# A change to a kernel

A Trainium2 kernel in Tile for eight cores. Each change is traced through the code before it is run; then its result is given, and at the end why.

## The inputs

From the reference program:

~~~python
kernel_name = 'mk_macaron_d1_jaxref_r2_6da5e8'
~~~

The reference program's inputs, by name, type and shape, before any split over the cores:

~~~text
L0_attn_x: bfloat16 [8, 1024, 512]
L0_attn_Wq: bfloat16 [512, 512]
L0_attn_bq: bfloat16 [512]
L0_attn_Wk: bfloat16 [512, 512]
L0_attn_bk: bfloat16 [512]
L0_attn_Wv: bfloat16 [512, 512]
L0_attn_bv: bfloat16 [512]
L0_attn_Wo: bfloat16 [512, 512]
L0_attn_bo: bfloat16 [512]
L0_ffn_w_router: bfloat16 [512, 32]
L0_ffn_w_gate: bfloat16 [32, 512, 512]
L0_ffn_w_up: bfloat16 [32, 512, 512]
L0_ffn_w_down: bfloat16 [32, 512, 512]
~~~

## The kernel

This version passes the check below. Parts that the changes do not touch are left out, as marked.

~~~python
import numpy as np
import concourse.bass as bass
import concourse.tile as tile
from concourse import mybir, replica_groups
from concourse.replica_groups import CoreAddress
F32 = mybir.dt.float32
F16 = mybir.dt.float16
BF16 = mybir.dt.bfloat16
I32 = mybir.dt.int32
U32 = mybir.dt.uint32
ALU = mybir.AluOpType
ACT = mybir.ActivationFunctionType
AX = mybir.AxisListType
GROUPS = [list(range(8))]
T, D, E, C = 8192, 512, 32, 320
MS = 108
CS = 3 * MS
EPS = 1e-5
def input_shard_spec():
    ax = ("core_a", "core_b", "hbm")
    return {
        "L0_ffn_w_gate": (ax, None, None),
        "L0_ffn_w_up": (ax, None, None),
        "L0_ffn_w_down": (ax, None, None),
    }
def _consts():
# ... lines 27 to 32 left out
    f32 = np.concatenate(
        [
            np.tile(e - 64.0, (128, 1)),
            np.tile((e % 4) * 8 * CS + (e // 4) * CS, (128, 1)),
# ... lines 37 to 43 left out
    f16 = np.concatenate(
        [
# ... lines 46 to 48 left out
            np.tile(slot, (128, 1)),
            tid1,
            tid2,
            np.tile(e - 64.0, (128, 8)),
# ... lines 53 to 62 left out
    ang = np.tile(fr, (8, 1))
    rope = np.stack([np.cos(ang), np.sin(ang)], 1).astype(np.float16)
    return f32, f16, sel, mask.astype(np.float16), rope
def kernel(tc, ins, outs):
# ... lines 67 to 69 left out
    xflat = x_in.rearrange("b t d -> (b t) d") if hasattr(x_in, "rearrange") else x_in[:, :, :].rearrange("b t d -> (b t) d")
# ... lines 71 to 74 left out
    with ExitStack() as st:
        cp = st.enter_context(tc.tile_pool(name="const", bufs=1))
        wp = st.enter_context(tc.tile_pool(name="wts", bufs=1))
        big = st.enter_context(tc.tile_pool(name="big", bufs=1))
        xpool = st.enter_context(tc.tile_pool(name="xpool", bufs=1))
        lnp = st.enter_context(tc.tile_pool(name="lnp", bufs=3))
        x0 = big.tile([128, 8, D], BF16, name="x0")
# ... lines 82 to 86 left out
        kf16 = cp.tile([128, cf16.shape[1]], F16, name="kf16")
        nc.scalar.dma_start(out=kf16[:], in_=nc.inline_tensor(cf16, name="kf16c")[:, :])
        wr = cp.tile([128, 4, E], BF16, name="wr")
        nc.scalar.dma_start(out=wr[:], in_=ins["L0_ffn_w_router"][:, :].rearrange("(k p) e -> p k e", p=128))
        kf32 = cp.tile([128, 64], F32, name="kf32")
        nc.scalar.dma_start(out=kf32[:], in_=nc.inline_tensor(cf32, name="kf32c")[:, :])
        ksel = cp.tile([32, 8], F16, name="ksel")
        nc.scalar.dma_start(out=ksel[:], in_=nc.inline_tensor(csel, name="kselc")[:, :])
        kmask = cp.tile([8, 128], F16, name="kmask")
# ... lines 96 to 99 left out
        U, ones, ident = kf16[:, 0:128], kf16[:, 128:256], kf16[:, 256:384]
# ... lines 101 to 103 left out
        eio = kf16[:, o : o + 256].rearrange("p (j e) -> p j e", e=E)
        perm = kf16[:, o + 256 : o + 384]
        rbase = kf32[:, 32:64].unsqueeze(1).to_broadcast([128, 8, 32])
        wg = wp.tile([128, 4, 4, D], BF16, name="wg")
        wu = wp.tile([128, 4, 4, D], BF16, name="wu")
        wd = wp.tile([128, 4, 4, D], BF16, name="wd")
        def load_expert(a, w, n):
            nc.sync.dma_start(
                out=w[:, a, :, :], in_=ins[f"L0_ffn_w_{n}"][a, :, :].rearrange("(k p) f -> p k f", p=128)
            )
# ... lines 114 to 116 left out
        wnat = xpool.tile([128, 4, 4, D], BF16, name="x2")
        identb = cp.tile([128, 128], BF16, name="identb")
        bqk = cp.tile([128, 3, 4], BF16, name="bqk")
        brow = cp.tile([128, 2, D], BF16, name="brow")
        cossin = cp.tile([128, 2, 1024], F16, name="cossin")
        bqkf = cp.tile([128, 3, 4], F32, name="bqkf")
        epst = cp.tile([128, 1], F32, name="epst")
        nc.vector.memset(epst[:], EPS)
        wT = {n: wp.tile([128, 4, D], BF16, name=f"wT{n}") for n in ("q", "k", "v", "o")}
        def late_loads(after):
            for a in range(2, 4):
                for w, n in ((wg, "gate"), (wu, "up"), (wd, "down")):
                    after(w[0:1, a, 0, 0:1])
                    load_expert(a, w, n)
            for i, n in enumerate(("q", "k", "v", "o")):
                after(wnat[0:1, i, 0, 0:1])
                nc.sync.dma_start(
                    out=wnat[:, i, :, :], in_=ins[f"L0_attn_W{n}"][:, :].rearrange("(k p) d -> p k d", p=128)
                )
            after(identb[0:1, 0:1])
            nc.sync.dma_start(
                out=identb[:], in_=nc.inline_tensor(np.eye(128).astype(ml_dtypes.bfloat16), name="identbc")[:, :]
            )
            after(cossin[0:1, 0, 0:1])
            nc.sync.dma_start(out=cossin[:], in_=nc.inline_tensor(crope, name="ropec")[:, :, :])
            after(brow[0:1, 1, 0:1])
            nc.sync.dma_start(out=brow[:, 1, :], in_=ins["L0_attn_bo"][:].unsqueeze(0).to_broadcast([128, D]))
            for i, n in enumerate(("bq", "bk", "bv")):
                after(bqk[0:1, i, 0:1])
                nc.sync.dma_start(out=bqk[:, i, :], in_=ins[f"L0_attn_{n}"][:].rearrange("(k p) -> p k", p=128))
        def prep_weights(pp):
            for i, n in enumerate(("v", "k", "q", "o")):
                for kd in range(4):
                    pt = pp.tile([128, D], BF16, name="ptr")
                    for ko in range(4):
                        nc.tensor.transpose(
                            pt[:, 128 * ko : 128 * ko + 128],
                            wnat[:, "qkvo".index(n), ko, 128 * kd : 128 * kd + 128],
                            identb[:],
                        )
                    eng = nc.vector.tensor_copy if kd % 2 else nc.scalar.copy
                    eng(out=wT[n][:, kd, :], in_=pt[:])
            nc.vector.tensor_copy(out=bqkf[:], in_=bqk[:])
        def stats(src, n, rows, tagp):
            st6 = lnp.tile([128, n, 6], F32, name=f"st6{tagp}")
            mv = lnp.tile([128, n, 2], F32, name=f"mv{tagp}")
            for i in range(n):
                nc.vector.bn_stats(out=st6[:rows, i, :], in_=src(i))
            for i in range(n):
                nc.vector.bn_aggr(out=mv[:rows, i, :], in_=st6[:rows, i, :])
            return mv
        def rstd_act(mv, n, rows, tagp):
            y = lnp.tile([128, n], F32, name=f"ly{tagp}")
            nc.scalar.activation(out=y[:rows], in_=mv[:rows, :, 1], func=ACT.Sqrt, bias=epst[:rows, 0:1], scale=1.0)
            nc.vector.reciprocal(out=y[:rows], in_=y[:rows])
            return y
        def rstd_dve(mv, n, rows, tagp):
            v = lnp.tile([128, n], F32, name=f"lv{tagp}")
            y = lnp.tile([128, n], F32, name=f"ly{tagp}")
            t = lnp.tile([128, n], F32, name=f"lt{tagp}")
            w = lnp.tile([128, n], F32, name=f"lw{tagp}")
# ... lines 178 to 195 left out
            return y
        def norm_dve(src, dst, n, rows, mv, y):
            for i in range(n):
                nc.vector.tensor_scalar(
                    out=dst(i),
                    in0=src(i),
                    scalar1=mv[:rows, i, 0:1],
                    scalar2=y[:rows, i : i + 1],
                    op0=ALU.subtract,
                    op1=ALU.mult,
                )
        def norm_act(src, dst, n, rows, mv, y, tagp):
            nb = lnp.tile([128, n], F32, name=f"nb{tagp}")
# ... lines 209 to 219 left out
        def transpose_tiles(pp, src, n, rows, dst, col):
            for i in range(n):
                pt = pp.tile([128, 4, 128], F16, name="ptr")
                for k in range(4):
                    nc.tensor.transpose(
                        pt[:, k, :rows], src[:rows, i, 128 * k : 128 * k + 128], ident[:rows, :rows]
                    )
                eng = nc.scalar.copy if i % 2 == 0 else nc.vector.tensor_copy
                eng(out=dst[:, :, col(i) : col(i) + rows], in_=pt[:, :, :rows])
        ytab = [nc.dram_tensor(f"ytab{l}", [4 * 8 * CS, D], BF16) for l in range(2)]
        xall = nc.dram_tensor("xall", [T, D], F16)
        mg = st.enter_context(tc.tile_pool(name="mg", bufs=1))
        def route_a(l, sp, lg, cnt, flag):
            m = sp.tile([128, 8], F32, name=f"mx{l}")
            nc.vector.tensor_reduce(out=m[:], in_=lg, axis=AX.X, op=ALU.max)
            mb = m[:].unsqueeze(2).to_broadcast([128, 8, E])
            eq = sp.tile([128, 8, E], F16, name=f"eq{l}")
            nc.vector.tensor_tensor(out=eq[:], in0=lg, in1=mb, op=ALU.is_equal)
            t1 = sp.tile([128, 8, E], F16, name=f"t1{l}")
            nc.vector.tensor_tensor(out=t1[:], in0=eq[:], in1=eio, op=ALU.mult)
            idx = sp.tile([128, 8], F16, name=f"idx{l}")
            nc.vector.tensor_reduce(out=idx[:], in_=t1[:], axis=AX.X, op=ALU.min)
            OH = sp.tile([128, 8, E], F16, name=f"OH{l}")
            nc.vector.tensor_tensor(
                out=OH[:], in0=eio, in1=idx[:].unsqueeze(2).to_broadcast([128, 8, E]), op=ALU.is_equal
            )
            return m, OH
        def counts(l, sp, OH, pc):
            for j in range(8):
                nc.tensor.matmul(
                    pc[0:1, 0:E], lhsT=ones[:, 0:1], rhs=OH[:, j, :], start=(j == 0), stop=(j == 7)
                )
            cnt = sp.tile([1, E], F16, name=f"cnt{l}")
            nc.vector.tensor_copy(out=cnt[:], in_=pc[0:1, 0:E])
            call = sp.tile([8, E], F16, name=f"call{l}")
            with tc.collective(replica_groups=GROUPS, shared_outs=[call[:]], sems=1) as cc:
                inc = cc.remote_dma_broadcast_einops(
                    call[:], cnt[:], remote_sem=cc.sems[0], repeat="R p f -> S (R p) f"
                )
                cc.wait_inc(cc.sems[0], inc, acquire=[call[:]])
            return call
        def moe(l, logits, gather_src, extra, tail):
            with ExitStack() as ms:
                sp = ms.enter_context(tc.tile_pool(name=f"m{l}", bufs=1))
                hp = ms.enter_context(tc.tile_pool(name=f"h{l}", bufs=2))
                pp = ms.enter_context(
                    tc.tile_pool(name=f"mp{l}", bufs=2, space=bass.MemoryType.PSUM, reuse_waits="tile")
                )
                def bank(name):
                    return pp.tile([128, 512], F32, name=name)
                lg = logits(sp, pp, bank)
                m, OH = route_a(l, sp, lg, None, None)
                call = counts(l, sp, OH, bank("up"))
                if l == 1:
                    send_xn(3)
                mb = m[:].unsqueeze(2).to_broadcast([128, 8, E])
                OHf = OH[:].rearrange("p j e -> p (j e)")
                prb = bank("yp")
                pr = prb[:, 0:256]
                nc.tensor.matmul(pr, lhsT=U, rhs=OHf, start=True, stop=False)
                for s in range(1, 8):
                    nc.tensor.matmul(
                        prb[:, s * E : 256], lhsT=ones, rhs=OHf[:, : (8 - s) * E], start=False, stop=False
                    )
                nc.tensor.matmul(
# ... lines 285 to 290 left out
                LT = sp.tile([128, 8, E], F16, name=f"LT{l}")
# ... lines 292 to 294 left out
                t2 = sp.tile([128, 8, E], F32, name=f"t2{l}")
# ... lines 296 to 298 left out
                pos = sp.tile([128, 8], F32, name=f"pos{l}")
                nc.vector.tensor_reduce(out=pos[:], in_=t2[:], axis=AX.X, op=ALU.add)
                OP = sp.tile([128, 8, CS], F16, name=f"OP{l}")
# ... lines 302 to 309 left out
                tab = sp.tile([32, CS], F16, name=f"tab{l}")
                nc.vector.tensor_copy(out=tab[:], in_=ptab[0:32, 0:CS])
                tin = sp.tile([32, CS], F16, name=f"tin{l}")
                with tc.collective(replica_groups=GROUPS, shared_outs=[tin[:]], sems=1) as cc:
                    inc = cc.remote_dma_broadcast_einops(
                        tin[:], tab[:], remote_sem=cc.sems[0], rearrange="R (S a) f -> S (R a) f"
                    )
                    cc.wait_inc(cc.sems[0], inc, acquire=[tin[:]])
                ind = sp.tile([32, CS], F16, name=f"ind{l}")
                nc.vector.tensor_scalar(out=ind[:], in0=tin[:], scalar1=1.0, scalar2=None, op0=ALU.min)
# ... lines 320 to 325 left out
                gi = sp.tile([128, 3, 4], I32, name=f"gi{l}")
# ... lines 327 to 329 left out
                xg = sp.tile([128, 12, D], gather_src.dtype, name=f"xg{l}")
                for a in range(4):
                    for i in range(3):
                        last = nc.gpsimd.indirect_dma_start(
                            out=xg[:MS, 3 * a + i, :],
                            out_offset=None,
                            in_=gather_src,
                            in_offset=bass.IndirectOffsetOnAxis(ap=gi[:MS, i, a : a + 1], axis=0),
                        )
                with tc.issue_after(last.ins):
                    extra(pp, xg)
                L = sp.tile([128, 8, E], F32, name=f"L{l}")
                nc.vector.tensor_tensor(out=L[:], in0=lg, in1=mb, op=ALU.subtract)
                gate = mg.tile([128, 8], F32, name="gate")
                acc = sp.tile([128, 8], F32, name=f"acc{l}")
                nc.vector.tensor_scalar(
                    out=acc[:], in0=pos[:], scalar1=float(C), scalar2=0.5, op0=ALU.is_lt, op1=ALU.mult
                )
                nc.vector.tensor_tensor(out=t2[:], in0=OH[:], in1=rbase, op=ALU.mult)
                rowf = sp.tile([128, 8], F32, name=f"rowf{l}")
                nc.vector.tensor_reduce(out=rowf[:], in_=t2[:], axis=AX.X, op=ALU.add)
                posc = sp.tile([128, 8], F32, name=f"posc{l}")
# ... lines 352 to 355 left out
                rowi = mg.tile([128, 8], I32, name="rowi")
                nc.vector.tensor_copy(out=rowi[:], in_=rowf[:])
                yv = ytab[l][:, :].rearrange("(a r p i) d -> a r p (i d)", a=4, r=8, i=3)
                for a in range(4):
                    if l == 0:
                        xgn = hp.tile([128, 3, D], F16, name="xgn")
# ... lines 362 to 368 left out
                    xT = hp.tile([128, 4, CS], F16, name="xT")
                    transpose_tiles(pp, xgn, 3, MS, xT, lambda i: MS * i)
                    hT = hp.tile([128, 4, CS], BF16, name="hT")
                    for mf in range(4):
# ... lines 373 to 383 left out
                        sg = hp.tile([128, CS], BF16, name="sg")
                        nc.scalar.activation(out=sg[:], in_=gp[:, 0:CS], func=ACT.Silu)
                        nc.vector.tensor_tensor(out=hT[:, mf, :], in0=up[:, 0:CS], in1=sg[:], op=ALU.mult)
                    yS = hp.tile([128, 3, D], BF16, name="yS")
# ... lines 388 to 400 left out
                    with tc.collective(replica_groups=GROUPS, shared_outs=[yv[a]], sems=1) as cc:
                        inc = cc.remote_dma_broadcast_einops(
                            yv[a], ysrc, remote_sem=cc.sems[0], repeat="R p f -> S R p f"
                        )
                        cc.wait_inc(cc.sems[0], inc, acquire=[yv[a]])
                with tc.issue_after(lastmm.ins), tc.issue_after(lastev.ins):
                    nc.scalar.activation(out=L[:], in_=L[:], func=ACT.Exp)
# ... lines 408 to 411 left out
            return gate, rowi
        def gather_y(l, gy, rowi, j):
            return nc.gpsimd.indirect_dma_start(
                out=gy[:, j, :],
                out_offset=None,
                in_=ytab[l][:, :],
                in_offset=bass.IndirectOffsetOnAxis(ap=rowi[:, j : j + 1], axis=0),
            )
        x1 = big.tile([128, 8, D], F32, name="x1")
        xn = big.tile([128, 8, D], F16, name="xn")
        def logits0(sp, pp, bank):
# ... lines 423 to 431 left out
            xnT = sp.tile([128, 4, 1024], F16, name="xnT")
            lg = bank("gp")[:, 0:256].rearrange("p (j e) -> p j e", e=E)
            transpose_tiles(pp, xn, 8, 128, xnT, lambda i: 128 * i)
            for j in range(8):
                for k in range(4):
                    nc.tensor.matmul(
                        lg[:, j, :],
                        lhsT=xnT[:, k, 128 * j : 128 * j + 128],
                        rhs=wr[:, k, :],
                        start=(k == 0),
                        stop=(k == 3),
                    )
            return lg
        def add_half_norm(dst, src):
            for j in range(8):
                xh = lnp.tile([128, D], F16, name="xh")
                nc.vector.tensor_scalar(out=xh[:], in0=xn[:, j, :], scalar1=0.5, scalar2=None, op0=ALU.mult)
                nc.gpsimd.tensor_tensor(out=dst[:, j, :], in0=xh[:], in1=src[:, j, :], op=ALU.add)
        def extra0(pp, xg):
            late_loads(lambda ap: nc.gpsimd.tensor_copy(out=ap, in_=xg[0:1, 11, 0:1]))
            add_half_norm(x1, x0)
        def tail0(pp):
            prep_weights(pp)
            dummy = lnp.tile([128, 1], F32, name="dummy")
            nc.scalar.activation(out=dummy[:], in_=epst[:], func=ACT.Sqrt)
        gate, rowi = moe(0, logits0, xflat, extra0, tail0)
        gy = mg.tile([128, 8, D], BF16, name="gy")
        xa = big.tile([128, 8, D], F16, name="x0")
        PEO = {mybir.EngineType.PE, mybir.EngineType.Activation}
        xav = xall[:, :].rearrange("(r q p j) d -> q r p (j d)", r=8, q=4, p=128)
        sc = 1.0 / float(np.sqrt(32.0))
        x2 = xpool.tile([128, 8, D], F32, name="x2")
        lgS = big.tile([128, 8, E], F32, name="lgS")
        with ExitStack() as as_:
            ap_ = as_.enter_context(tc.tile_pool(name="att", bufs=1, reuse_waits="tile"))
            wk = as_.enter_context(tc.tile_pool(name="attw", bufs=3, reuse_waits="tile"))
            xaT = ap_.tile([128, 4, 1024], F16, name="xaT")
            qT = ap_.tile([128, 4, 1024], F16, name="qT")
            kT = ap_.tile([128, 4, 1024], F16, name="kT")
            v = ap_.tile([128, 8, D], F16, name="v")
            oT = ap_.tile([128, 4, 1024], F16, name="oT")
            cneg = ap_.tile([128, 1], F32, name="cneg")
            with tc.tile_pool(name="pq1", bufs=2, space=bass.MemoryType.PSUM, reuse_waits="tile") as pp:
                mvs, rss, pms = {}, {}, {}
                for j in range(8):
                    gather_y(0, gy, rowi, j)
                with tc.manual_schedule(engines=PEO | {mybir.EngineType.DVE}):
                    for jj in range(12):
                        if jj < 8:
# ... lines 481 to 490 left out
                            y = rss[j] = lnp.tile([128, 1], F32, name="lyb")
# ... lines 492 to 503 left out
                        if 3 <= jj < 11:
                            j = jj - 3
                            pms[j] = pm = pp.tile([128, 512], F32, name="pm")
# ... lines 507 to 517 left out
                def qk(n, dst, bi, g, h):
                    cs = slice(512 * h, 512 * h + 512)
                    pm = pp.tile([128, 512], F32, name="pm")
                    for k in range(4):
                        nc.tensor.matmul(
                            pm[:],
                            lhsT=wT[n][:, k, 128 * g : 128 * g + 128],
                            rhs=xaT[:, k, cs],
                            start=(k == 0),
                            stop=(k == 3),
                        )
                    q0 = wk.tile([128, 512], F16, name="q0")
                    nc.scalar.activation(
                        out=q0[:], in_=pm[:], func=ACT.Identity, bias=bqkf[:, bi, g : g + 1], scale=1.0
                    )
                    pr = pp.tile([128, 512], F32, name="pr")
                    nc.tensor.matmul(pr[:], lhsT=perm, rhs=q0[:], start=True, stop=True)
                    ta = wk.tile([128, 512], F16, name="ta")
                    tb = wk.tile([128, 512], F16, name="tb")
                    nc.gpsimd.tensor_tensor(out=ta[:], in0=q0[:], in1=cossin[:, 0, cs], op=ALU.mult)
                    nc.vector.tensor_tensor(out=tb[:], in0=pr[:], in1=cossin[:, 1, cs], op=ALU.mult)
                    nc.vector.tensor_tensor(out=dst[:, g, cs], in0=ta[:], in1=tb[:], op=ALU.add)
                for h in range(2):
                    qk("k", kT, 1, 0, h)
                for h in range(2):
                    qk("q", qT, 0, 0, h)
                m4 = ap_.tile([128, 4], F32, name="m4")
                for hd in range(4):
                    ps = pp.tile([128, 512], F32, name="smp")
# ... lines 547 to 555 left out
                m1 = ap_.tile([128, 1], F32, name="m1")
                nc.vector.tensor_reduce(out=m1[:], in_=m4[:], axis=AX.X, op=ALU.add)
                m1h = ap_.tile([128, 1], F16, name="m1h")
                nc.vector.tensor_scalar(out=m1h[:], in0=m1[:], scalar1=-sc / 512.0, scalar2=None, op0=ALU.mult)
                pcn = pp.tile([128, 512], F32, name="smp")
# ... lines 561 to 568 left out
            xnT2 = ap_.tile([128, 4, 256], F16, name="xnT2")
            smax = ap_.tile([128, 16], F32, name="smax")
            smin = ap_.tile([128, 16], F32, name="smin")
            def send_xn(qc):
                with tc.collective(replica_groups=GROUPS, shared_outs=[xav[qc]], sems=1) as cc:
                    inc = cc.remote_dma_broadcast_einops(
                        xav[qc],
                        xn[:, 2 * qc : 2 * qc + 2, :].rearrange("p j d -> p (j d)"),
                        remote_sem=cc.sems[0],
                        repeat="R p f -> S R p f",
                    )
                    cc.wait_inc(cc.sems[0], inc, acquire=[xav[qc]])
            def token_tail(psm, qc):
                js = (2 * qc, 2 * qc + 1)
                for j in js:
                    po = psm.tile([128, D], F32, name="av" if qc == 3 and j == js[0] else "misc")
                    for g in range(4):
                        nc.tensor.matmul(
                            po[:],
                            lhsT=oT[:, g, 128 * j : 128 * j + 128],
                            rhs=wT["o"][:, g, :],
                            start=(g == 0),
                            stop=(g == 3),
                        )
                        yield
                    nc.vector.tensor_tensor(out=x2[:, j, :], in0=x1[:, j, :], in1=po[:], op=ALU.add)
                src = lambda i: x2[:, js[i], :]
                mv = stats(src, 2, 128, "c")
                y = (rstd_act if qc == 3 else rstd_dve)(mv, 2, 128, "c")
                norm_dve(src, lambda i: xn[:, js[i], :], 2, 128, mv, y)
                if qc < 3:
                    send_xn(qc)
                for _ in range(2):
                    yield
                pt = psm.tile([128, 4, 2, 128], F16, name="misc")
                for i, j in enumerate(js):
                    for k in range(4):
                        nc.tensor.transpose(pt[:, k, i, :], xn[:, j, 128 * k : 128 * k + 128], ident)
                nc.vector.tensor_copy(out=xnT2[:].rearrange("p k (i c) -> p k i c", i=2), in_=pt[:])
                yield
                yield
                pl = psm.tile([128, 2, E], F32, name="misc")
                for i, j in enumerate(js):
                    for k in range(4):
                        nc.tensor.matmul(
                            pl[:, i, :],
                            lhsT=xnT2[:, k, 128 * i : 128 * i + 128],
                            rhs=wr[:, k, :],
                            start=(k == 0),
                            stop=(k == 3),
                        )
                nc.vector.tensor_copy(out=lgS[:, js[0] : js[1] + 1, :], in_=pl[:])
                yield
            with tc.tile_pool(name="ps1", bufs=3, space=bass.MemoryType.PSUM, reuse_waits="tile") as pss, tc.tile_pool(
                name="ps2", bufs=1, space=bass.MemoryType.PSUM, reuse_waits="tile"
            ) as psa, tc.tile_pool(name="pP", bufs=5, reuse_waits="tile") as pP:
                steps = [(qc, g, kp) for qc in range(4) for g in range(4) for kp in range(4)]
                P_of, av_of = {}, {}
                def scores(n):
                    qc, g, kp = steps[n]
                    cs = slice(256 * qc, 256 * qc + 256)
                    sl = [pss.tile([128, 2, 2, 256], F32, name="s2") for _ in range(2)]
                    for kk in range(2):
                        kt = 2 * kp + kk
                        for hd in range(4):
                            r0 = 32 * hd
                            nc.tensor.matmul(
                                sl[hd // 2][:, hd % 2, kk, :],
                                lhsT=kT[r0 : r0 + 32, g, 128 * kt : 128 * kt + 128],
                                rhs=qT[r0 : r0 + 32, g, cs],
                                start=True,
                                stop=True,
                                tile_position=(r0, 0),
                            )
                    P_of[n] = []
                    for s in sl:
                        P = pP.tile([128, 2, 2, 256], BF16, name="P")
                        nc.scalar.activation(out=P[:], in_=s[:], func=ACT.Exp, bias=cneg[:, 0:1], scale=sc)
                        P_of[n].append(P)
                def accum(n):
                    qc, g, kp = steps[n]
                    cs = slice(256 * qc, 256 * qc + 256)
                    if kp == 0:
                        av_of[g] = psa.tile([128, 2, 256], F32, name="av")
                    av = av_of[g]
                    P = P_of.pop(n)
                    for w in range(2):
                        for kk in range(2):
                            kt = 2 * kp + kk
                            for hd in range(4):
                                r0 = 32 * hd
                                hc = 128 * g + r0
                                nc.tensor.matmul(
                                    av[r0 : r0 + 32, w, :],
                                    lhsT=v[:, kt, hc : hc + 32] if w == 0 else ones[:, 0:32],
                                    rhs=P[hd // 2][:, hd % 2, kk, :],
                                    start=(w == 0 and kt == 0),
                                    stop=(w == 1 and kt == 7),
                                    tile_position=(0, r0),
                                )
                    if kp == 3:
                        avs = wk.tile([128, 2, 256], F32, name="avs")
                        nc.vector.tensor_copy(out=avs[:], in_=av[:])
                        rc = wk.tile([128, 256], F32, name="rc")
                        nc.vector.reciprocal(out=rc[:], in_=avs[:, 1, :])
                        nc.vector.tensor_tensor(out=rc[:], in0=avs[:, 0, :], in1=rc[:], op=ALU.mult)
                        nc.vector.tensor_scalar(
                            out=oT[:, g, cs], in0=rc[:], scalar1=bqkf[:, 2, g : g + 1], scalar2=None, op0=ALU.add
                        )
                        u = 4 * qc + g
                        nc.vector.tensor_reduce(
                            out=smax[:, u : u + 1], in_=avs[:, 1, :], axis=AX.X, op=ALU.max
                        )
                        nc.vector.tensor_reduce(
                            out=smin[:, u : u + 1], in_=avs[:, 1, :], axis=AX.X, op=ALU.min
                        )
                with tc.manual_schedule(engines=PEO):
                    filler, wait = iter(()), 0
                    scores(0)
                    for n in range(len(steps)):
                        if n + 1 < len(steps):
                            scores(n + 1)
                        accum(n)
                        if wait:
                            wait -= 1
                        else:
                            next(filler, None)
                        if n % 16 == 15:
                            assert next(filler, None) is None
                            filler, wait = token_tail(psa, n // 16), 2
                    for _ in filler:
                        pass
        fo = big.tile([128, 8, D], BF16, name="x0")
        gate, rowi = moe(
            1, lambda sp, pp, bank: lgS[:], xall[:, :], lambda pp, xg: add_half_norm(x2, x2), lambda pp: None
        )
        gy = mg.tile([128, 8, D], BF16, name="gy")
        lands = [wp.tile([128, 2, 8, D], BF16, name=n) for n in ("wg", "wu", "wd")]
        halves = [wp.tile([128, 4, D], BF16, name=f"wT{n}") for n in ("q", "k")]
        def slot(r, q):
            if r < 7:
                return lands[(r - 1) // 2][:, (r - 1) % 2, 2 * q : 2 * q + 2, :]
            return halves[q // 2][:, 2 * (q % 2) : 2 * (q % 2) + 2, :]
        node = lambda arm, r: replica_groups.logical_to_physical_core_id(
            arm.logical - arm.logical % 8 + r, arm.node_id_4
        )
        shared = [t[:] for t in lands + halves]
        def combine(j):
            gather_y(1, gy, rowi, j)
            nc.vector.scalar_tensor_tensor(
                out=fo[:, j, :],
                in0=gy[:, j, :],
                scalar=gate[:, j : j + 1],
                in1=x2[:, j, :],
                op0=ALU.mult,
                op1=ALU.add,
            )
        with tc.collective(replica_groups=GROUPS, shared_outs=shared, sems=4) as cc:
            def send(q):
                for arm in tc.SwitchCoreId([mybir.EngineType.Pool], n=128):
                    r = arm.logical % 8
# ... lines 730 to 740 left out
                    else:
                        if q == 0:
                            cc.wait_entry_barrier(synchronizes=shared)
                        cc.wait_inc(
                            cc.sems[q],
                            sum(bin(x).count("1") for x in masks[1:]),
# ... lines 747 to 767 left out
~~~

## The check

Each version is built for the chip and then run in the instruction-level simulator with its race detector on. The run must end, and the outputs must be finite and agree with the reference within bounds. A version can fail by a data race, a semaphore race, a deadlock, NaN or inf, wrong values, a read of memory that it has not written, or a refusal by the build. The simulator fills memory that was never written with NaN and refuses most reads of bytes that still belong to an earlier tile. Tile gives a tile its slot at its first write; tiles of one tag take their slots in the order in which the code first writes them, while other ready work may be reordered; a deadlock over slots is found when the kernel is built.

## Change 1, to the kernel above

~~~diff
--- before.py
+++ after.py
@@ -229,36 +229,38 @@
         ytab = [nc.dram_tensor(f"ytab{l}", [4 * 8 * CS, D], BF16) for l in range(2)]
         xall = nc.dram_tensor("xall", [T, D], F16)
         mg = st.enter_context(tc.tile_pool(name="mg", bufs=1))
-        def route_a(l, sp, lg, cnt, flag):
-            m = sp.tile([128, 8], F32, name=f"mx{l}")
-            nc.vector.tensor_reduce(out=m[:], in_=lg, axis=AX.X, op=ALU.max)
-            mb = m[:].unsqueeze(2).to_broadcast([128, 8, E])
-            eq = sp.tile([128, 8, E], F16, name=f"eq{l}")
-            nc.vector.tensor_tensor(out=eq[:], in0=lg, in1=mb, op=ALU.is_equal)
-            t1 = sp.tile([128, 8, E], F16, name=f"t1{l}")
-            nc.vector.tensor_tensor(out=t1[:], in0=eq[:], in1=eio, op=ALU.mult)
-            idx = sp.tile([128, 8], F16, name=f"idx{l}")
-            nc.vector.tensor_reduce(out=idx[:], in_=t1[:], axis=AX.X, op=ALU.min)
-            OH = sp.tile([128, 8, E], F16, name=f"OH{l}")
-            nc.vector.tensor_tensor(
-                out=OH[:], in0=eio, in1=idx[:].unsqueeze(2).to_broadcast([128, 8, E]), op=ALU.is_equal
-            )
-            return m, OH
-        def counts(l, sp, OH, pc):
-            for j in range(8):
-                nc.tensor.matmul(
-                    pc[0:1, 0:E], lhsT=ones[:, 0:1], rhs=OH[:, j, :], start=(j == 0), stop=(j == 7)
-                )
-            cnt = sp.tile([1, E], F16, name=f"cnt{l}")
-            nc.vector.tensor_copy(out=cnt[:], in_=pc[0:1, 0:E])
-            call = sp.tile([8, E], F16, name=f"call{l}")
-            with tc.collective(replica_groups=GROUPS, shared_outs=[call[:]], sems=1) as cc:
+        class Route:
+            def __init__(self, l):
+                self.l = l
+                self.m = mg.tile([128, 8], F32, name="mx")
+                self.eq = mg.tile([128, 8, E], F16, name="eq")
+                self.idx = mg.tile([128, 8], F16, name="idx")
+                self.OH = mg.tile([128, 8, E], F16, name="OH")
+                self.cnt = mg.tile([1, E], F16, name="cnt")
+                self.call = mg.tile([8, E], F16, name="call")
+            def run(self, lg, pc):
+                self.lg = lg
+                nc.vector.tensor_reduce(out=self.m[:], in_=lg, axis=AX.X, op=ALU.max)
+                self.mb = self.m[:].unsqueeze(2).to_broadcast([128, 8, E])
+                nc.vector.tensor_tensor(out=self.eq[:], in0=lg, in1=self.mb, op=ALU.is_equal)
+                nc.vector.tensor_tensor(out=self.eq[:], in0=self.eq[:], in1=eio, op=ALU.mult)
+                nc.vector.tensor_reduce(out=self.idx[:], in_=self.eq[:], axis=AX.X, op=ALU.min)
+                nc.vector.tensor_tensor(
+                    out=self.OH[:], in0=eio, in1=self.idx[:].unsqueeze(2).to_broadcast([128, 8, E]), op=ALU.is_equal
+                )
+                for j in range(8):
+                    nc.tensor.matmul(
+                        pc[0:1, 0:E], lhsT=ones[:, 0:1], rhs=self.OH[:, j, :], start=(j == 0), stop=(j == 7)
+                    )
+                nc.vector.tensor_copy(out=self.cnt[:], in_=pc[0:1, 0:E])
+                gather_small(self.call, self.cnt)
+        def gather_small(dst, src):
+            with tc.collective(replica_groups=GROUPS, shared_outs=[dst[:]], sems=1) as cc:
                 inc = cc.remote_dma_broadcast_einops(
-                    call[:], cnt[:], remote_sem=cc.sems[0], repeat="R p f -> S (R p) f"
-                )
-                cc.wait_inc(cc.sems[0], inc, acquire=[call[:]])
-            return call
-        def moe(l, logits, gather_src, extra, tail):
+                    dst[:], src[:], remote_sem=cc.sems[0], repeat="R p f -> S (R p) f"
+                )
+                cc.wait_inc(cc.sems[0], inc, acquire=[dst[:]])
+        def moe(l, rt, logits, gather_src, extra, tail):
             with ExitStack() as ms:
                 sp = ms.enter_context(tc.tile_pool(name=f"m{l}", bufs=1))
                 hp = ms.enter_context(tc.tile_pool(name=f"h{l}", bufs=2))
@@ -267,12 +269,9 @@
                 )
                 def bank(name):
                     return pp.tile([128, 512], F32, name=name)
-                lg = logits(sp, pp, bank)
-                m, OH = route_a(l, sp, lg, None, None)
-                call = counts(l, sp, OH, bank("up"))
-                if l == 1:
-                    send_xn(3)
-                mb = m[:].unsqueeze(2).to_broadcast([128, 8, E])
+                if logits is not None:
+                    rt.run(logits(sp, pp, bank), bank("up"))
+                lg, mb, OH, call = rt.lg, rt.mb, rt.OH, rt.call
                 OHf = OH[:].rearrange("p j e -> p (j e)")
                 prb = bank("yp")
                 pr = prb[:, 0:256]
@@ -337,7 +336,7 @@
                             in_offset=bass.IndirectOffsetOnAxis(ap=gi[:MS, i, a : a + 1], axis=0),
                         )
                 with tc.issue_after(last.ins):
-                    extra(pp, xg)
+                    extra(hp, xg)
                 L = sp.tile([128, 8, E], F32, name=f"L{l}")
                 nc.vector.tensor_tensor(out=L[:], in0=lg, in1=mb, op=ALU.subtract)
                 gate = mg.tile([128, 8], F32, name="gate")
@@ -442,19 +441,19 @@
                         stop=(k == 3),
                     )
             return lg
-        def add_half_norm(dst, src):
+        def add_half_norm(hp, dst, src):
             for j in range(8):
-                xh = lnp.tile([128, D], F16, name="xh")
+                xh = hp.tile([128, D], F16, name="xh")
                 nc.vector.tensor_scalar(out=xh[:], in0=xn[:, j, :], scalar1=0.5, scalar2=None, op0=ALU.mult)
                 nc.gpsimd.tensor_tensor(out=dst[:, j, :], in0=xh[:], in1=src[:, j, :], op=ALU.add)
-        def extra0(pp, xg):
+        def extra0(hp, xg):
             late_loads(lambda ap: nc.gpsimd.tensor_copy(out=ap, in_=xg[0:1, 11, 0:1]))
-            add_half_norm(x1, x0)
+            add_half_norm(hp, x1, x0)
         def tail0(pp):
             prep_weights(pp)
             dummy = lnp.tile([128, 1], F32, name="dummy")
             nc.scalar.activation(out=dummy[:], in_=epst[:], func=ACT.Sqrt)
-        gate, rowi = moe(0, logits0, xflat, extra0, tail0)
+        gate, rowi = moe(0, Route(0), logits0, xflat, extra0, tail0)
         gy = mg.tile([128, 8, D], BF16, name="gy")
         xa = big.tile([128, 8, D], F16, name="x0")
         PEO = {mybir.EngineType.PE, mybir.EngineType.Activation}
@@ -619,88 +618,157 @@
                         )
                 nc.vector.tensor_copy(out=lgS[:, js[0] : js[1] + 1, :], in_=pl[:])
                 yield
-            with tc.tile_pool(name="ps1", bufs=3, space=bass.MemoryType.PSUM, reuse_waits="tile") as pss, tc.tile_pool(
-                name="ps2", bufs=1, space=bass.MemoryType.PSUM, reuse_waits="tile"
-            ) as psa, tc.tile_pool(name="pP", bufs=5, reuse_waits="tile") as pP:
-                steps = [(qc, g, kp) for qc in range(4) for g in range(4) for kp in range(4)]
-                P_of, av_of = {}, {}
-                def scores(n):
-                    qc, g, kp = steps[n]
-                    cs = slice(256 * qc, 256 * qc + 256)
-                    sl = [pss.tile([128, 2, 2, 256], F32, name="s2") for _ in range(2)]
-                    for kk in range(2):
-                        kt = 2 * kp + kk
-                        for hd in range(4):
-                            r0 = 32 * hd
+            zero = ap_.tile([128, 1], F32, name="zero")
+            nc.vector.memset(zero[:], 0.0)
+            def row_maxima(pss, psa, pP):
+                mx = pP.tile([128, 8, 16], F32, name="rmx", bufs=1)
+                mT = pP.tile([128, 1024], BF16, name="rmT", bufs=1)
+                mn = pP.tile([128, 8, 16], BF16, name="rmn", bufs=1)
+                for j in range(8):
+                    for h in range(16):
+                        g, r0 = h // 4, 32 * (h % 4)
+                        s2 = pss.tile([128, 2, 2, 256], F32, name="s2")
+                        sf = s2[:].rearrange("p a b c -> p (a b c)")
+                        for kh in range(2):
                             nc.tensor.matmul(
-                                sl[hd // 2][:, hd % 2, kk, :],
-                                lhsT=kT[r0 : r0 + 32, g, 128 * kt : 128 * kt + 128],
-                                rhs=qT[r0 : r0 + 32, g, cs],
+                                sf[:, 512 * kh : 512 * kh + 512],
+                                lhsT=qT[r0 : r0 + 32, g, 128 * j : 128 * j + 128],
+                                rhs=kT[r0 : r0 + 32, g, 512 * kh : 512 * kh + 512],
                                 start=True,
                                 stop=True,
                                 tile_position=(r0, 0),
                             )
-                    P_of[n] = []
-                    for s in sl:
-                        P = pP.tile([128, 2, 2, 256], BF16, name="P")
-                        nc.scalar.activation(out=P[:], in_=s[:], func=ACT.Exp, bias=cneg[:, 0:1], scale=sc)
-                        P_of[n].append(P)
-                def accum(n):
-                    qc, g, kp = steps[n]
-                    cs = slice(256 * qc, 256 * qc + 256)
-                    if kp == 0:
-                        av_of[g] = psa.tile([128, 2, 256], F32, name="av")
-                    av = av_of[g]
-                    P = P_of.pop(n)
-                    for w in range(2):
+                        nc.vector.tensor_reduce(out=mx[:, j, h : h + 1], in_=sf, axis=AX.X, op=ALU.max)
+                    nc.vector.tensor_scalar(
+                        out=mn[:, j, :], in0=mx[:, j, :], scalar1=-1.0, scalar2=None, op0=ALU.mult
+                    )
+                    pt = psa.tile([128, 128], BF16, name="misc")
+                    nc.tensor.transpose(pt[0:16, :], mn[:, j, :], identb[:])
+                    nc.vector.tensor_copy(out=mT[0:16, 128 * j : 128 * j + 128], in_=pt[0:16, :])
+                return mT
+            def attend(exact):
+                with tc.tile_pool(name=f"ps1{exact}", bufs=3, space=bass.MemoryType.PSUM, reuse_waits="tile") as pss, tc.tile_pool(
+                    name=f"ps2{exact}", bufs=1, space=bass.MemoryType.PSUM, reuse_waits="tile"
+                ) as psa, tc.tile_pool(name=f"pP{exact}", bufs=3 if exact else 5, reuse_waits="tile") as pP:
+                    steps = [(qc, g, kp) for qc in range(4) for g in range(4) for kp in range(4)]
+                    P_of, av_of = {}, {}
+                    mT = row_maxima(pss, psa, pP) if exact else None
+                    def scores(n):
+                        qc, g, kp = steps[n]
+                        cs = slice(256 * qc, 256 * qc + 256)
+                        sl = [pss.tile([128, 2, 2, 256], F32, name="s2") for _ in range(2)]
                         for kk in range(2):
                             kt = 2 * kp + kk
                             for hd in range(4):
                                 r0 = 32 * hd
-                                hc = 128 * g + r0
                                 nc.tensor.matmul(
-                                    av[r0 : r0 + 32, w, :],
-                                    lhsT=v[:, kt, hc : hc + 32] if w == 0 else ones[:, 0:32],
-                                    rhs=P[hd // 2][:, hd % 2, kk, :],
-                                    start=(w == 0 and kt == 0),
-                                    stop=(w == 1 and kt == 7),
-                                    tile_position=(0, r0),
+                                    sl[hd // 2][:, hd % 2, kk, :],
+                                    lhsT=kT[r0 : r0 + 32, g, 128 * kt : 128 * kt + 128],
+                                    rhs=qT[r0 : r0 + 32, g, cs],
+                                    start=True,
+                                    stop=not exact,
+                                    tile_position=(r0, 0),
                                 )
-                    if kp == 3:
-                        avs = wk.tile([128, 2, 256], F32, name="avs")
-                        nc.vector.tensor_copy(out=avs[:], in_=av[:])
-                        rc = wk.tile([128, 256], F32, name="rc")
-                        nc.vector.reciprocal(out=rc[:], in_=avs[:, 1, :])
-                        nc.vector.tensor_tensor(out=rc[:], in0=avs[:, 0, :], in1=rc[:], op=ALU.mult)
-                        nc.vector.tensor_scalar(
-                            out=oT[:, g, cs], in0=rc[:], scalar1=bqkf[:, 2, g : g + 1], scalar2=None, op0=ALU.add
-                        )
-                        u = 4 * qc + g
-                        nc.vector.tensor_reduce(
-                            out=smax[:, u : u + 1], in_=avs[:, 1, :], axis=AX.X, op=ALU.max
-                        )
-                        nc.vector.tensor_reduce(
-                            out=smin[:, u : u + 1], in_=avs[:, 1, :], axis=AX.X, op=ALU.min
-                        )
-                with tc.manual_schedule(engines=PEO):
-                    filler, wait = iter(()), 0
-                    scores(0)
-                    for n in range(len(steps)):
-                        if n + 1 < len(steps):
-                            scores(n + 1)
-                        accum(n)
-                        if wait:
-                            wait -= 1
-                        else:
-                            next(filler, None)
-                        if n % 16 == 15:
-                            assert next(filler, None) is None
-                            filler, wait = token_tail(psa, n // 16), 2
-                    for _ in filler:
-                        pass
+                                if exact:
+                                    hh = 4 * g + hd
+                                    nc.tensor.matmul(
+                                        sl[hd // 2][:, hd % 2, kk, :],
+                                        lhsT=identb[0:16, hh : hh + 1].to_broadcast([16, 128]),
+                                        rhs=mT[0:16, cs],
+                                        start=False,
+                                        stop=True,
+                                    )
+                        P_of[n] = []
+                        for s in sl:
+                            P = pP.tile([128, 2, 2, 256], BF16, name="P")
+                            nc.scalar.activation(out=P[:], in_=s[:], func=ACT.Exp, bias=(zero if exact else cneg)[:, 0:1], scale=sc)
+                            P_of[n].append(P)
+                    def accum(n):
+                        qc, g, kp = steps[n]
+                        cs = slice(256 * qc, 256 * qc + 256)
+                        if kp == 0:
+                            av_of[g] = psa.tile([128, 2, 256], F32, name="av")
+                        av = av_of[g]
+                        P = P_of.pop(n)
+                        for w in range(2):
+                            for kk in range(2):
+                                kt = 2 * kp + kk
+                                for hd in range(4):
+                                    r0 = 32 * hd
+                                    hc = 128 * g + r0
+                                    nc.tensor.matmul(
+                                        av[r0 : r0 + 32, w, :],
+                                        lhsT=v[:, kt, hc : hc + 32] if w == 0 else ones[:, 0:32],
+                                        rhs=P[hd // 2][:, hd % 2, kk, :],
+                                        start=(w == 0 and kt == 0),
+                                        stop=(w == 1 and kt == 7),
+                                        tile_position=(0, r0),
+                                    )
+                        if kp == 3:
+                            avs = wk.tile([128, 2, 256], F32, name="avs")
+                            nc.vector.tensor_copy(out=avs[:], in_=av[:])
+                            rc = wk.tile([128, 256], F32, name="rc")
+                            nc.vector.reciprocal(out=rc[:], in_=avs[:, 1, :])
+                            nc.vector.tensor_tensor(out=rc[:], in0=avs[:, 0, :], in1=rc[:], op=ALU.mult)
+                            nc.vector.tensor_scalar(
+                                out=oT[:, g, cs], in0=rc[:], scalar1=bqkf[:, 2, g : g + 1], scalar2=None, op0=ALU.add
+                            )
+                            u = 4 * qc + g
+                            nc.vector.tensor_reduce(
+                                out=smax[:, u : u + 1], in_=avs[:, 1, :], axis=AX.X, op=ALU.max
+                            )
+                            nc.vector.tensor_reduce(
+                                out=smin[:, u : u + 1], in_=avs[:, 1, :], axis=AX.X, op=ALU.min
+                            )
+                    with tc.manual_schedule(engines=PEO):
+                        filler, wait = iter(()), 0
+                        scores(0)
+                        for n in range(len(steps)):
+                            if n + 1 < len(steps):
+                                scores(n + 1)
+                            accum(n)
+                            if wait:
+                                wait -= 1
+                            else:
+                                next(filler, None)
+                            if n % 16 == 15:
+                                assert next(filler, None) is None
+                                filler, wait = token_tail(psa, n // 16), 2
+                        for _ in filler:
+                            pass
+            rt = Route(1)
+            def route():
+                with tc.tile_pool(name="prt", bufs=1, space=bass.MemoryType.PSUM, reuse_waits="tile") as pp:
+                    pc = pp.tile([128, 512], F32, name="prt")
+                    rt.run(lgS[:], pc)
+                send_xn(3)
+            attend(False)
+            fl = ap_.tile([128, 4], F32, name="fl")
+            flh = ap_.tile([128, 1], F16, name="flh")
+            nc.vector.tensor_reduce(out=fl[:, 0:1], in_=smax[:], axis=AX.X, op=ALU.max)
+            nc.vector.tensor_reduce(out=fl[:, 1:2], in_=smin[:], axis=AX.X, op=ALU.min)
+            nc.vector.tensor_scalar(out=fl[:, 2:3], in0=fl[:, 0:1], scalar1=1e33, scalar2=None, op0=ALU.is_lt)
+            nc.vector.tensor_scalar(out=fl[:, 3:4], in0=fl[:, 1:2], scalar1=1e-30, scalar2=None, op0=ALU.is_gt)
+            nc.vector.tensor_tensor(out=flh[:], in0=fl[:, 2:3], in1=fl[:, 3:4], op=ALU.mult)
+            fls = ap_.tile([1, 1], F16, name="fls")
+            fla = ap_.tile([8, 1], F16, name="fla")
+            fli = ap_.tile([1, 1], I32, name="fli")
+            with tc.tile_pool(name="pfl", bufs=1, space=bass.MemoryType.PSUM, reuse_waits="tile") as pp:
+                pf = pp.tile([128, 512], F32, name="pfl")
+                nc.tensor.matmul(pf[0:1, 0:1], lhsT=ones[:, 0:1], rhs=flh[:], start=True, stop=True)
+                nc.vector.tensor_copy(out=fls[:], in_=pf[0:1, 0:1])
+                gather_small(fla, fls)
+                pf2 = pp.tile([128, 512], F32, name="pfl2")
+                nc.tensor.matmul(pf2[0:1, 0:1], lhsT=ones[0:8, 0:1], rhs=fla[:], start=True, stop=True)
+                nc.vector.tensor_copy(out=fli[:], in_=pf2[0:1, 0:1])
+            route()
+            good = nc.values_load(fli[0:1, 0:1], min_val=0, max_val=1024)
+            with tc.If(good < 1024):
+                attend(True)
+                route()
         fo = big.tile([128, 8, D], BF16, name="x0")
         gate, rowi = moe(
-            1, lambda sp, pp, bank: lgS[:], xall[:, :], lambda pp, xg: add_half_norm(x2, x2), lambda pp: None
+            1, rt, None, xall[:, :], lambda hp, xg: add_half_norm(hp, x2, x2), lambda pp: None
         )
         gy = mg.tile([128, 8, D], BF16, name="gy")
         lands = [wp.tile([128, 2, 8, D], BF16, name=n) for n in ("wg", "wu", "wd")]
~~~

### Trace

1. Hunks in order.
   - `route_a` and `counts` become `Route`. Its six `mg` tags (`mx`, `eq`, `idx`, `OH`, `cnt`, `call`) have bufs=1, and `t1` merges into `eq`.
   - `gather_small` carries the collective of `counts`.
   - `moe` takes `rt`, and `send_xn(3)` leaves it.
   - `extra` receives `hp`, and `xh` moves from `lnp` (bufs=3) to `hp` (bufs=2).
   - The attention becomes `attend(exact)`, with pools per call: `ps1` 3 slots, `ps2` 1 slot per tag, `pP` 5 or 3.
   - `row_maxima`, `zero`, `route()`, the flag tiles, `values_load` and `tc.If(good < 1024)` are new.

2. `Route` for l=0. `eq` is written by `is_equal`, then multiplied in place by `eio` with identical patterns. Elements keep their positions, so `eq` then holds what `t1` held. `idx`, `OH`, the eight matmuls into `pc[0:1, 0:E]` and the copy to `cnt` follow in the old order. `self.lg` and `self.mb` are set in `run`, before `lg, mb, OH, call = rt.lg, rt.mb, rt.OH, rt.call`. This closes for layer 0.

3. Can `Route(1)` take the slots of `Route(0)` too early, or block on them? Its tiles are created before `attend(False)`, but first written in `route()`. The last reads of layer 0's `OH`, `mb` and `call` lie in `moe(0, ...)`, earlier in code and needing nothing from layer 1. With bufs=1 the first write of the second `mx` waits for that release. No cycle forms. `route()` inside the `If` rewrites the same tile objects, so no further slot is asked for.

4. Space. `mg` gains 32+512+16+512+64+64 = 1200 B. `lnp` loses 3 × 1024, `hp` gains 2 × 1024, and `sp` loses about 1.7 KB. The new `ap_` tiles are a few bytes each before padding. In `attend(True)`, `P` is 2·2·256·2 = 2048 B; three make 6144, plus `rmx` 512, `rmT` 2048 and `rmn` 256: 8960 B, below the 10240 B of five `P` slots. Growth is nil or negative.

5. PSUM in `attend`. `s2` is 4096 B, two banks, times 3 = 6. `av` is 2 KiB and `misc` is one bank, so 8 in all. `row_maxima` adds only a `misc` tile and reuses `s2`. The pools of `attend(False)` leave scope before `pfl` (2 tags, 2 banks) and `prt` (1 bank) open. The `with` nesting closes the space question.

6. `attend(False)` by hand. n=0: `scores(0)` writes two `P`, `scores(1)` two more, then `accum(0)` reads the first two. Four are live against 5 slots. `s2`: the fourth tile takes the slot freed by the first Exp. At n=16, `filler, wait = token_tail(psa, 0), 2` is already set, as formerly. At n=63 no `scores` is issued and the last filler drains. `stop=not exact` is True and the bias is `cneg`. This is the old computation.

7. `send_xn(3)` now runs in `route()` after `rt.run`. Are the bytes ready? `xn[:, 6:8, :]` is written by `norm_dve` with qc=3 in the final filler, drained by `for _ in filler`. The gathers from `xall[:, :]` come later, in `moe(1, ...)`, after `cc.wait_inc(..., acquire=[xav[qc]])`. The order holds, and `lgS` is complete for all eight j by then.

8. Flag. `u = 4 * qc + g` runs 0..15, so every column of `smax` and `smin` is written. On each partition `flh` is 1 if the sums are in range. The ones matmul gives 128 and `fls` holds it exactly in F16. Eight rows of `fla` times `ones[0:8, 0:1]` give 1024, converted to I32. Every core sums the same eight values, so all cores branch alike. The max 1024 matches `max_val=1024`. The matmul operands are both F16, on partitions starting at 0, and VectorE reads one PSUM input. These operands are legal.

9. Is the branch taken on the check's inputs? The passing version takes `cneg` as its only bias and divides by the same sums. A finite result needs nonzero finite sums; the range 1e-30 to 1e33 is wide. Lines of `cneg` are partly left out, so the sums are not computable, but ordinary float32 inputs put them well inside. The branch would be skipped, yet must still build.

10. `attend(True)` with three `P` slots. n=0: P0a, P0b and P1a fill the slots; P1b needs P0a released, which `accum(0)` does, later in the code. Does this cycle? On ACT, the Exp for P1b blocks. On PE the order is scores(0), scores(1), accum(0). scores(1) needs the `s2` slot freed by the Exp of P0a, and `accum(0)` needs P0a and P0b only. PE therefore reaches `accum(0)` without P1b and frees the slot. A middle trip n=30 and the last overlap n=62 have the same shape: `accum(n)` never needs a `P` of n+1. Filler on PE before a blocked Exp asks DVE work, not a later `P`. With order kept per engine no cycle exists. If the manual order were a total order across PE and ACT, the build would find a deadlock; the printed lines do not settle that, although nothing in them asks for it.

11. Accumulation in exact mode. For each hd and kk, the score matmul with `start=True` is followed at once by the mask matmul with `start=False`. The Trainium skill's PSUM page says a starting matmul clears bits of the whole bank. kk=1 in the same bank starts after kk=0's pair is finished, so no sum is lost. `s2[:, hd%2, ...]` steps 2048 B, so each head has its own bank. `identb[0:16, hh:hh+1]` broadcast gives row hh of `mT` on every output partition: the negated maximum of that query. The algebra is right.

12. Suspicion: the mask matmul sits on rows 0..15, the score on row tile r0, both into one bank. The Trainium skill's PSUM page warns that different row tiles must not write one bank at the same time. For hd=1 the score is at 32 and the mask at 0, with only queue order between them. That is a real exposure on the fallback path. It bites only if the branch runs, and step 9 has it skipped.

13. `row_maxima` operands. Each `sf` half is 512 fp32, one bank. `mn` is BF16 and the transpose goes to a BF16 `pt`, matching dtypes. `mT[0:16]` is fully written for j=0..7 before `scores`. `identb` is loaded in `late_loads` into `cp` and stays live.

14. Rewrites inside the `If`. `x2` is rebuilt from `x1`, `po` and the new `oT`, never from itself, so a second pass is sound. The sends to `xall` and `call` repeat through collectives with their own entry and wait, uniformly across cores. Whether the builder accepts collectives inside a conditional, the printed lines do not show; that is the chief build risk. Also new is the 2-byte row sent in `gather_small(fla, fls)`.

15. `xh` in `hp`: j=0 and 1 take two slots, and j=2 waits for the GpSimd add of j=0, which frees it and needs nothing later. This closes.

16. Weighing. Nothing certain fails on the executed path. The riskiest new access is the read of `xall` and `rt.call` after the conditional, closed by `cc.wait_inc(cc.sems[0], inc, acquire=[xav[qc]])` and its twin in `gather_small`. Remaining doubts are the slot wait of step 10, found at build if it cycles, and the conditional collectives. The forecast is a pass, with a build-time deadlock as the next likeliest end.

Verdict before the run: it passes the check (chance of passing: 62 in 100).

### Result

The version failed with a data race.

~~~text
concourse.bass_interp.WorkerRaceCondition: Worker process crashed during simulation: 1 (exit code 1), 2 (exit code 1), 3 (exit code 1), 4 (exit code 1), 5 (exit code 1), 6 (exit code 1), 7 (exit code 1), 8 (exit code 1)
Worker 1 raised bass_rust.PsumBankConflict: PSUM bank conflict (core 0): PE WRITE(s2_4458) and the earlier PE WRITE(s2_4458) both use PSUM bank 3, partitions 0-31, and nothing orders them: the earlier instruction is PE instruction #4880 and engine PE is only synchronized with PE instructions through #4866. PSUM collision: two Tensor Engine matmuls from different row tiles (stationary operands at SBUF partitions 32 and 0, tiling mode 32x128) write the same PSUM bank quadrant (partitions 0-127 and 0-127) without ordering. The PE array runs different row tiles of one tiling mode concurrently; on  [cut]
Prior Instruction I-4462 :  PE Matmult out=[dt.float32@s2_4458_set+512:[[1024, 128], [1, 256]]] in=[dt.float16@qT_1049_set+131072:[[4096, 32], [1, 256]], dt.float16@kT_1050_set+131072:[[4096, 32], [1, 128]]] start_tensor_calc=True stop_tensor_calc=False tile_size=(32, 128) tile_position=(32, 0) ldweights=False  layer=timed_kernel
Current Instruction I-4463 :  PE Matmult out=[dt.float32@s2_4458_set+512:[[1024, 128], [1, 256]]] in=[dt.bfloat16@rmT_3910_set:[[1024, 16], [1, 256]], dt.bfloat16@identb_139_set+1:[[128, 16], [0, 128]]] start_tensor_calc=False stop_tensor_calc=True tile_size=(32, 128) tile_position=(0, 0) ldweights=False  layer=timed_kernel
Prior Instruction Traceback:
File "kernel.py", line 767, in kernel
attend(True)
File "kernel.py", line 725, in attend
scores(0)
File "kernel.py", line 664, in scores
nc.tensor.matmul(
~~~

## Trying a fix

Step 12 found it: I-4462 is `scores(0)`'s score for hd=1, kk=0 (`qT` from partition 32), and I-4463 its mask (`mT`, `identb` column 1, partition 0), both at `s2` offset 512, bank 3. The run reached the `If` arm. The mask needs row tile `r0`.

~~~diff
--- before.py
+++ after.py
@@ -624,5 +624,6 @@
                 mx = pP.tile([128, 8, 16], F32, name="rmx", bufs=1)
                 mT = pP.tile([128, 1024], BF16, name="rmT", bufs=1)
-                mn = pP.tile([128, 8, 16], BF16, name="rmn", bufs=1)
+                mn = pP.tile([128, 4, 32], BF16, name="rmn", bufs=1)
+                nc.vector.memset(mn[:], 0.0)
                 for j in range(8):
                     for h in range(16):
@@ -641,9 +642,13 @@
                         nc.vector.tensor_reduce(out=mx[:, j, h : h + 1], in_=sf, axis=AX.X, op=ALU.max)
                     nc.vector.tensor_scalar(
-                        out=mn[:, j, :], in0=mx[:, j, :], scalar1=-1.0, scalar2=None, op0=ALU.mult
+                        out=mn[:, :, 0:4],
+                        in0=mx[:, j, :].rearrange("p (g d) -> p d g", d=4),
+                        scalar1=-1.0,
+                        scalar2=None,
+                        op0=ALU.mult,
                     )
                     pt = psa.tile([128, 128], BF16, name="misc")
-                    nc.tensor.transpose(pt[0:16, :], mn[:, j, :], identb[:])
-                    nc.vector.tensor_copy(out=mT[0:16, 128 * j : 128 * j + 128], in_=pt[0:16, :])
+                    nc.tensor.transpose(pt[:], mn[:].rearrange("p d c -> p (d c)"), identb[:])
+                    nc.vector.tensor_copy(out=mT[:, 128 * j : 128 * j + 128], in_=pt[:])
                 return mT
             def attend(exact):
@@ -671,11 +676,11 @@
                                 )
                                 if exact:
-                                    hh = 4 * g + hd
                                     nc.tensor.matmul(
                                         sl[hd // 2][:, hd % 2, kk, :],
-                                        lhsT=identb[0:16, hh : hh + 1].to_broadcast([16, 128]),
-                                        rhs=mT[0:16, cs],
+                                        lhsT=identb[r0 : r0 + 32, r0 + g : r0 + g + 1].to_broadcast([32, 128]),
+                                        rhs=mT[r0 : r0 + 32, cs],
                                         start=False,
                                         stop=True,
+                                        tile_position=(r0, 0),
                                     )
                         P_of[n] = []
~~~

Score and mask now share row tile `r0`, so queue order suffices within each bank. Head 4g+hd sits in row 32·hd+g of `mT`, the row `identb` selects; the other rows are zero, not unwritten. `rmn` stays 256 B and `rmT` 2048 B, so space is unchanged. The risks are the permuted view in `tensor_scalar` and a later fault of the conditional collectives, which this run had not reached. A pass is likelier than not. Chance of passing: 70 in 100.

The patched version passed the check.

The run confirms that the patched version, not run on a chip, builds and passes with both matmuls on row tile `r0`. This cures the fault: the fallback and its maxima stay, and the diff puts no new ordering between the score and its mask. It gives up only the 16-row contraction, now 32 rows with zeros in most, and the batched `rmn`, now one buffer rewritten for each j. The memset and the permuted view were tested only together with the rest.

## Why change 1 failed

The rule comes from the message and the PSUM page of the Trainium skill: different row tiles of one tiling mode must not write one bank and quadrant without ordering, and queue order does not supply it. Within one call of `scores`, the kernel before the change was protected because each head has its own bank and row tile.

A chip that takes the branch would be harmed: that page measured error 1004 for four or more fp32 columns.

The trace in hindsight. Step 12 found the pair and then let it go: "It bites only if the branch runs, and step 9 has it skipped." Step 9 rested on "ordinary float32 inputs put them well inside", though it had conceded that the sums are not computable. The traceback goes through `attend(True)` into `scores(0)` and names a simulated PE instruction, so the fallback was executed. Why its guard let it through, the message does not say. A finite result under the old kernel also never established that every sum lies between 1e-30 and 1e33. Step 16 inherited the error: its "Nothing certain fails on the executed path" is false, and it did not list this pair among its remaining doubts. The printed `tile_position=(r0, 0)` beside a mask matmul on partitions 0 to 15 was enough to rank the race first.

Step 11 checked the accumulation bits and the algebra for that pair, but not the row tiles. The doubts over `P` slots and over collectives inside `tc.If` did not materialize: the failing version was built with both and ran as far as `scores(0)` of `attend(True)`, and the patched version passed with the three `P` slots and the conditional collectives unchanged.

To carry over. When two matmuls of one tiling mode write the same PSUM bank and quadrant, accumulating or not, check that the operands of both start in the same row tile, or that something beyond queue order puts one after the other; a fault on a fallback path may be discounted only if the printed code proves that the path is not run.
